# A change to a kernel

A Trainium2 kernel in raw Bass. Each change is traced through the code before it is run; then its result is given, and at the end why.

## The inputs

From the reference program:

~~~python
kernel_name = 'mk_adaln_d2_jaxref_r8_ab4df4'
~~~

The reference program's inputs, by name, type and shape:

~~~text
L0_attn_x: float32 [4, 1024, 128]
L0_attn_Wi: float32 [512, 128]
L0_attn_conv_w: float32 [256, 1, 4]
L0_attn_conv_b: float32 [256]
L0_attn_Wx: float32 [96, 256]
L0_attn_Wdt: float32 [256, 64]
L0_attn_bdt: float32 [256]
L0_attn_A_log: float32 [256, 16]
L0_attn_Dp: float32 [256]
L0_attn_Wo: float32 [128, 256]
L0_ffn_router_w: float32 [8, 128]
L0_ffn_w_gate: float32 [8, 256, 128]
L0_ffn_w_up: float32 [8, 256, 128]
L0_ffn_w_down: float32 [8, 128, 256]
L0_c: float32 [4, 128]
L0_wmod: float32 [128, 768]
L1_attn_W_in: float32 [128, 772]
L1_attn_conv_w: float32 [512, 4]
L1_attn_conv_b: float32 [512]
L1_attn_dt_bias: float32 [4]
L1_attn_A_log: float32 [4]
L1_attn_D: float32 [4]
L1_attn_rms_w: float32 [256]
L1_attn_W_out: float32 [256, 128]
L1_attn_ln_g: float32 [128]
L1_attn_ln_b: float32 [128]
L1_ffn_gate_w: float32 [8, 128]
L1_ffn_gate_b: float32 [8]
L1_ffn_expert_bias: float32 [8]
L1_ffn_w1: float32 [8, 128, 512]
L1_ffn_b1: float32 [8, 512]
L1_ffn_w2: float32 [8, 512, 128]
L1_ffn_b2: float32 [8, 128]
L1_c: float32 [4, 128]
L1_wmod: float32 [128, 768]
~~~

## The kernel

This version passes the check below. Parts that the changes do not touch are left out, as marked.

~~~python
from contextlib import ExitStack
import concourse.bass as bass
from concourse import mybir
ALU = mybir.AluOpType
ACT = mybir.ActivationFunctionType
F32 = mybir.dt.float32
BF16 = mybir.dt.bfloat16
F16 = mybir.dt.float16
AX = mybir.AxisListType.X
P = 128
NBATCH = 4
SEQ = 1024
TOKENS = NBATCH * SEQ
TILES = TOKENS // P
BT = SEQ // P
COL = 512
NCOL = SEQ // COL
TAPS = 4
PAD = TAPS - 1
# ... lines 20 to 26 left out
NE = 8
D_STATE = 128
HEADS = 4
HD = D_IN // HEADS
F1 = 512
CHOICES = (2, 1)
SLOTS = tuple(c * TILES + NE for c in CHOICES)
WIDTH = (3 * F0, 2 * F1 + F1 // P + P)
# ... lines 35 to 42 stand in the diff
    TOTAL = NBATCH * UNITS
    BS, CS, BUS, HS, DS, XS = 4, 5, 5, 6, 5, 3
    LEAD = 3
    on_pool = lambda g: g % UNITS % 3 == 2
# ... lines 47 to 55 left out
    CHAIN = 8
# ... lines 57 to 68 left out
    ROWS, STORE_ROWS, LOAD_ROWS, WEIGH_OUT, FIRST_MOD, LAYER1 = 3, 11, 13, 18, 12, 4
# ... lines 70 to 115 left out
    with ExitStack() as ctx:
        sb = lambda name, shape, dt=F32: ctx.enter_context(nc.sbuf_tensor("ma_" + name, shape, dt))
        sem = lambda name: m.kept.enter_context(nc.semaphore("ma_" + name))
        y_ps = ctx.enter_context(nc.psum_tensor("y_ps", [P, HALVES, COL], F32))
# ... lines 120 to 137 left out
        rows = [nc.dram_tensor(f"bc_rows{b}", (2 * N0, SEQ), F32).ap() for b in range(NBATCH)]
# ... lines 139 to 152 left out
        block = ctx.enter_context(nc.Block())
# ... lines 154 to 178 left out
        def _(sp):
            def store(b):
                sp.wait_ge(piece_read, read("low", b, NCOL - 1))
                sp.dma_start(rows[b], low[RANK:RANK + 2 * N0, :]).then_inc(stored, 16)
            def store_half(c):
                sp.wait_ge(piece_read, read("low", 0, c))
                sp.dma_start(rows[0][:, col(c)], low[RANK:RANK + 2 * N0, col(c)]).then_inc(stored, 16)
            def load_b(g):
                b, c, n = g // UNITS, half_of(g), g % N0
                if g < UNITS and n == 0:
                    sp.wait_ge(stored, 16 * (c + 1))
                elif g % UNITS == 0:
                    sp.wait_ge(stored, 16 * (b + 2))
                if g >= BS:
                    sp.wait_ge(bu_done, g - BS + 1)
                sp.dma_start(row_b[g % BS][:], rows[b][2 * n, col(c)].partition_broadcast(P)).then_inc(loaded_b[g % BS], 16)
            def load_c(g):
                b, c, n = g // UNITS, half_of(g), g % N0
                if g >= CS:
                    before = g - CS
                    sp.wait_ge(product_done, vector_products[before + 1])
                    if pool_products[before + 1]:
                        sp.wait_ge(pool_product_done, pool_products[before + 1])
                sp.dma_start(row_c[g % CS][:], rows[b][2 * n + 1, col(c)].partition_broadcast(P)
                             ).then_inc(loaded_c[g % CS], 16)
            def store_rows(b):
                sp.wait_ge(piece_read, read("back", b, 1))
                sp.dma_start(m.xs[0][b * SEQ:(b + 1) * SEQ, :].rearrange("(t p) d -> p t d", p=P), hat[:]
                             ).then_inc(m.rows_stored, 16)
# ... lines 208 to 210 left out
            def load_modulation():
                sp.wait_ge(rows_moved, 16)
                sp.dma_start(m.gate[:, 0, 0], m.mod_rows[:, 2, :].partition_broadcast(P)).then_inc(rows_moved, 16)
            def load_x(b, part, s):
                tiles = slice(part.start, part.stop)
                sp.dma_start(m.X[:, b * BT + part.start:b * BT + part.stop, :],
                             a["L0_attn_x"][b].rearrange("(t p) d -> p t d", p=P)[:, tiles, :]).then_inc(s, 16)
            def load(dst, src, s):
                sp.dma_start(dst, src).then_inc(s, 16)
# ... lines 220 to 251 left out
            def load_for_route():
                load(m.router[:], a["router_T"], m.later_loaded)
                load(m.beforeb[:], a["beforeb"], m.later_loaded)
                load(m.onesb[:], a["onesb"], m.later_loaded)
                load(m.counth[:], a["counth"].partition_broadcast(P), m.later_loaded)
# ... lines 257 to 262 stand in the diff
            def load_vectors():
                load(m.cb1[:], a["cb1"], m.later_loaded)
                load(m.dtb1[:], a["L1_attn_dt_bias"].partition_broadcast(P), m.later_loaded)
                load(m.d1[:], a["d1"], m.later_loaded)
                load(m.gate1[:], a["gate_T"], m.later_loaded)
            for g in range(TOTAL):
# ... lines 269 to 285 left out
                if g + 2 < TOTAL:
                    load_b(g + 2)
                if g > 0:
# ... lines 289 to 295 stand in the diff
                for k in taps:
                    mm = pe.matmul(bank, weights(k), m.hT[:, b, c * COL + k:c * COL + k + COL],
                                   start=(k == taps[0]), stop=(k == taps[-1]))
# ... lines 299 to 310 left out
            def make(key, bank):
                kind, b, i = key
                if kind == "turn":
# ... lines 314 to 317 left out
                    source = xn[b] if b < 2 else hat
# ... lines 319 to 402 left out
            for key in early_keys:
                bank, before = first_banks[key]
# ... lines 405 to 437 left out
        def _(act):
# ... lines 439 to 446 left out
            def read_piece(key):
                kind, b, i = key
# ... lines 449 to 492 left out
            def state_decay(g, j):
# ... lines 494 to 501 left out
                else:
                    before, side = (s - DS) // 2, (s - DS) % 2
# ... lines 504 to 616 left out
        def _(pool):
# ... lines 618 to 637 left out
            def moments(b):
                tiles = slice(b * BT, (b + 1) * BT)
# ... lines 640 to 643 left out
                before = CHAIN * b
# ... lines 645 to 696 left out
        def _(dve):
            def scan(g, j):
# ... lines 699 to 713 left out
                dst = h[g % HS][:, j, :] if on_pool(g) else d[:]
# ... lines 715 to 724 left out
            def gate(b, c):
# ... lines 726 to 733 left out
            def add_out(b, q):
                dve.wait_ge(out_done, 2 * b + q + 1)
                xs = m.X[:, b * BT + 4 * q:b * BT + 4 * q + 4, :]
                dve.tensor_tensor(xs, xs, piece[:].rearrange("p (t d) -> p t d", t=4), ALU.add).then_inc(x_done, 1)
            def count(t):
# ... lines 739 to 747 left out
            def settle():
                dve.wait_ge(prep, preps[0])
# ... lines 750 to 852 left out
            for t in range(TILES - COL // P, TILES):
                count(t)
def route(nc, a, m, layer):
    choices = CHOICES[layer]
    slots = SLOTS[layer]
    tag = f"r{layer}_"
# ... lines 859 to 864 stand in the diff
    with ExitStack() as ctx:
        sb = lambda name, shape, dt=F32: ctx.enter_context(nc.sbuf_tensor(tag + name, shape, dt))
        sem = lambda name: m.kept.enter_context(nc.semaphore(tag + name))
        ahead_ps = ctx.enter_context(nc.psum_tensor(tag + "ahead_ps", [P, TILES * NE], F32))
        total_ps = ctx.enter_context(nc.psum_tensor(tag + "total_ps", [P, TILES * NE], F32))
        R = [P, TILES, NE]
# ... lines 871 to 879 left out
        used, upto_e, start = (sb(n, [P, NE]) for n in ("used", "upto_e", "start"))
        past_tile = sb("past_tile", [1, slots, NE])
        owner = sb("owner", [1, slots])
        take_ps = ctx.enter_context(nc.psum_tensor(tag + "take_ps", [P, slots], F32))
# ... lines 884 to 887 left out
        at_spot = sb("at_spot", [P, choices, TILES, P], F16)
        in_slot = sb("in_slot", [P, choices, TILES, slots], F16)
        step, chosen_done, counted, marked, taken, split, spot_step = (
# ... lines 891 to 896 stand in the diff
            mean, var, tmp = (sb(n, [P, BT]) for n in ("mean", "var", "tmp"))
            hat_ps = [ctx.enter_context(nc.psum_tensor(f"{tag}hat_ps{i}", [P, COL], F32)) for i in range(2)]
            lg_ps = ctx.enter_context(nc.psum_tensor(tag + "lg_ps", [P, BT * NE], F32))
            moment_step, root_step, hat_done, act_hat_done, turned, written, lg_done, back_done, back_read = (
                sem(n) for n in "moment_step root_step hat_done act_hat_done turned written lg_done back_done "
                "back_read".split())
        block = ctx.enter_context(nc.Block())
        @block.tensor
        def _(pe):
            if layer == 0:
                for r in range(2):
                    pe.wait_ge(hat_done if r else act_hat_done, HALF)
                    for t in range(HALF):
                        tr = pe.transpose(hat_ps[r][:, t * P:(t + 1) * P], hat[:, r * HALF + t, :], m.ident[:])
                    tr.then_inc(turned, 1)
                for r in range(2):
                    pe.wait_ge(written, r + 1)
                    for t in range(r * HALF, (r + 1) * HALF):
                        mm = pe.matmul(lg_ps[:, t * NE:(t + 1) * NE], m.hT[:, LAST, PAD + t * P:PAD + (t + 1) * P],
                                       m.router[:], start=True, stop=True)
                mm.then_inc(lg_done, 1)
                for r in range(2):
                    for t in range(r * HALF, (r + 1) * HALF):
                        tr = pe.transpose(hat_ps[r][:, t % HALF * P:(t % HALF + 1) * P],
                                          m.hT[:, LAST, PAD + t * P:PAD + (t + 1) * P], m.ident[:])
                    tr.then_inc(back_done, 1)
            pe.wait_ge(chosen_done, done)
            flat = chosen[:].rearrange("p t e -> p (t e)")
            pe.matmul(ahead_ps[:], m.beforeb[:], flat, start=True, stop=True)
            pe.matmul(total_ps[:], m.onesb[:], flat, start=True, stop=True).then_inc(counted, 1)
            for k in range(choices):
                for t in range(TILES):
                    if t % MARK == 0:
                        g = (k * TILES + t) // MARK
                        pe.wait_ge(marked, marks + own_marks(g + 1))
                        if g in by_act:
                            pe.wait_ge(spot_step, act_marks + 2 * by_act.index(g) + 2)
                    mm = pe.matmul(take_ps[:], at_spot[:, k, t, :], in_slot[:, k, t, :], start=(k + t == 0),
                                   stop=(k == choices - 1 and t == TILES - 1))
            mm.then_inc(taken, 1)
        @block.scalar
        def _(act):
            if layer == 0:
                act.wait_ge(moment_step, 1)
                act.activation(var[:], var[:], ACT.Ln).then_inc(root_step, 1)
                act.wait_ge(root_step, 1)
                act.activation(var[:], var[:], ACT.Exp, scale=-0.5).then_inc(root_step, 1)
                act.wait_ge(moment_step, 2)
                for t in range(HALF):
                    act.activation(hat[:, t, :], m.X[:, LAST * BT + t, :], ACT.Identity, bias=tmp[:, t:t + 1],
                                   scale=var[:, t:t + 1]).then_inc(act_hat_done, 1)
                for r in range(2):
                    act.wait_ge(turned, r + 1)
                    act.activation(m.hT[:, LAST, PAD + r * COL:PAD + (r + 1) * COL], hat_ps[r][:], ACT.Identity,
                                   bias=m.shift[:, 0, 1, LAST:], scale=m.scale[:, 0, 1, LAST:]).then_inc(written, 1)
                for r in range(2):
                    act.wait_ge(back_done, r + 1)
                    act.activation(hat[:, r * HALF:(r + 1) * HALF, :], hat_ps[r][:].rearrange("p (t d) -> p t d", t=HALF),
                                   ACT.Copy).then_inc(back_read, 1)
            act.wait_ge(split, done)
            for i, g in enumerate(by_act):
                k, t0 = divmod(g * MARK, TILES)
                for t in range(t0, t0 + MARK):
                    near = act.activation(at_spot[:, k, t, :], m.counth[:], ACT.Abs, bias=spot_below[:, k, t:t + 1])
                near.then_inc(spot_step, 1)
                act.wait_ge(spot_step, act_marks + 2 * i + 1)
                group = at_spot[:, k, t0:t0 + MARK, :]
                act.activation(group, group, ACT.Relu, scale=-1.0, bias=1.0).then_inc(spot_step, 1)
        @block.vector
        def _(dve):
            steps = m.route_steps
            def step_of(ins):
                steps[0] += 1
                ins.then_inc(step, 1)
            def settle():
                dve.wait_ge(step, steps[0])
            def then(ins):
                step_of(ins)
                settle()
            def norm_last():
                tiles = slice(LAST * BT, TILES)
# ... lines 978 to 988 left out
                for t in range(HALF, BT):
                    dve.tensor_scalar(hat[:, t, :], m.X[:, LAST * BT + t, :], mean[:, t:t + 1], var[:, t:t + 1],
                                      ALU.subtract, ALU.mult).then_inc(hat_done, 1)
# ... lines 992 to 1004 left out
            if layer == 0:
                norm_last()
                choose_two(slice(0, LAST * BT))
                dve.wait_ge(lg_done, 1)
                then(dve.tensor_copy(m.logits[0][:, LAST * BT * NE:], lg_ps[:]))
# ... lines 1010 to 1015 stand in the diff
            dve.wait_ge(counted, done)
            total = total_ps[:].rearrange("p (t e) -> p t e", t=TILES)
            ahead = ahead_ps[:].rearrange("p (t e) -> p t e", t=TILES)
# ... lines 1019 to 1034 left out
            where = m.where[:, 0:choices, :]
# ... lines 1036 to 1043 left out
            for k in range(choices):
                for g in range(TILES // MARK):
                    T = slice(g * MARK, (g + 1) * MARK)
                    of = k * (TILES // MARK) + g
                    before = marks + own_marks(of)
                    A, B = [P, MARK, P], [P, MARK, slots]
                    dve.tensor_tensor(in_slot[:, k, T, :], m.counth[:, 0:slots].unsqueeze(1).broadcast_to(B),
                                      slot[:, k, T].unsqueeze(2).broadcast_to(B), ALU.is_equal).then_inc(marked, 1)
                    if of not in by_act:
# ... lines 1053 to 1059 stand in the diff
                                   upto_e[0:1, :].unsqueeze(1).broadcast_to(S), ALU.is_ge))
            then(dve.tensor_reduce(owner[:], past_tile[:], AX, ALU.add))
# ... lines 1062 to 1068 stand in the diff
                sp.dma_start(m.w[0][:], a["experts0"]).then_inc(m.late, 16)
                for dst, block in ((m.gate[:, 0, 1], 5), (m.gate[:, 1, 1], 11), (m.lng_gate[:], 12), (m.lnb_gate[:], 13)):
                    sp.dma_start(dst, m.mod_rows[:, block, :].partition_broadcast(P)).then_inc(m.late, 16)
                sp.wait_ge(back_read, 2)
                sp.dma_start(m.xs[0][LAST * SEQ:, :].rearrange("(t p) d -> p t d", p=P), hat[:]).then_inc(m.rows_stored, 16)
                sp.wait_ge(m.rows_stored, 16 * NBATCH)
            else:
                own = WIDTH[1] - P
                sp.dma_start(m.w[1][:, :, 0:own], a["experts1"]).then_inc(m.late, 16)
                sp.dma_start(m.w[1][:, :, own:], a["L1_ffn_b2"].partition_broadcast(P)).then_inc(m.late, 16)
            sp.wait_ge(m.late, LATE[layer])
def sorted_experts(nc, m, layer):
    slots = SLOTS[layer]
    FB = (F0 if layer == 0 else F1) // P
# ... lines 1083 to 1089 stand in the diff
        sem = lambda name: m.sems["so_" + name]
# ... lines 1091 to 1122 stand in the diff
                if s >= 2:
                    pe.wait_ge(ht_done, base + s - 1)
                for f in range(UP // P):
                    mm = pe.matmul(up_ps[s % 2][:, f * P:(f + 1) * P], w[s % WS][:, f * P:(f + 1) * P], xt[s % 2][:],
                                   start=True, stop=True)
                mm.then_inc(up_done, 1)
            def narrow(s):
                pe.wait_ge(ht_done, base + s + 1)
                if s >= 2:
# ... lines 1132 to 1143 stand in the diff
        @block.scalar
        def _(act):
            def read_turned(s):
                act.wait_ge(turned, base + s + 1)
                if s >= 2:
                    act.wait_ge(up_done, base + s - 1)
                act.activation(xt[s % 2][:], xt_ps[s % 2][:, 0:P], ACT.Copy).then_inc(turn_read, 1)
            def activate(s):
                act.wait_ge(up_done, base + s + 1)
                if layer == 0:
                    if s >= 2:
                        act.wait_ge(ht_done, base + s - 1)
                    act.activation(act_g[s % 2][:], up_ps[s % 2][:, 0:F0], ACT.Silu).then_inc(act_done, 1)
                else:
                    if s >= HS:
                        act.wait_ge(out_done, base + s - HS + 1)
                    for f in range(FB):
# ... lines 1161 to 1168 stand in the diff
        @block.vector
        def _(dve):
            registers = [dve.alloc_register(f"{tag}owner{i}") for i in range(READ)]
            def copy_weights(s):
                if s % READ == 0:
                    dve.load(registers, m.owner[0:1, s:s + READ])
                if s >= WS:
                    dve.wait_ge(out_read, base + s - WS + 1)
                expert = dve.snap(registers[s % READ], min_val=0, max_val=NE - 1)
                dve.tensor_copy(w[s % WS][:], m.w[layer][:, bass.ds(expert, 1), :].rearrange("p o f -> p (o f)")
                                ).then_inc(copied, 1)
            def multiply(s):
                dve.wait_ge(act_done, base + s + 1)
                if s >= HS:
                    dve.wait_ge(out_done, base + s - HS + 1)
# ... lines 1184 to 1253 stand in the diff
    GROUP, GROUPS, FETCH = 4, 2, 4
    CONV = (2, 3)
    GATHERS = (2, 2, 2, 2, 2, 2, 2, 2)
    FIRST_GATHERS = (0, 0, 2, 2, 3, 3, 3, 3)
    SILU = 6
    CS, AHEAD = 3, 4
    valid = lambda b: 0 <= b < NBATCH
# ... lines 1261 to 1301 left out
    updates = lambda T: T // BT * UPDATES + min(T % BT, UPDATES)
    upfreed = lambda T: T // BT * UPDATES + max(T % BT - 1, 0)
    states = lambda T: T // BT * UPDATES + max(T % BT, 1) - 1
    with ExitStack() as ctx:
        sb = lambda name, shape, dt=F32: ctx.enter_context(nc.sbuf_tensor("mi_" + name, shape, dt))
        two = lambda name, shape: [sb(f"{name}{i}", shape) for i in range(2)]
        sem = lambda name: m.kept.enter_context(nc.semaphore("mi_" + name))
# ... lines 1309 to 1315 left out
        fetched_rows = [[sb(f"y{i}_{k}", [P, GROUP, P]) for k in range(2)] for i in range(FETCH)]
# ... lines 1317 to 1319 left out
        outs = two("outs", [P, BT, P])
# ... lines 1321 to 1323 left out
        xdt, xdd, S = (two(n, [P, HEADS, HD]) for n in ("xdt", "xdd", "S"))
# ... lines 1325 to 1330 left out
        rows = [nc.dram_tensor(f"cs_rows{b}", (BT * HEADS, P), F32).ap() for b in range(NBATCH)]
# ... lines 1332 to 1336 left out
        R = [P, TILES, NE]
# ... lines 1338 to 1345 left out
        (piece_done, piece_read, silu_done, conv_step, combined, small, hats_done, n10_var, n10_rstd, n10_xn,
         ln_var, ln_rstd, ln_shift, ln_applied, n11_var, n11_rstd, n11_xn, added,
         dt_done, dtv_done, dt_step, soft_done, dA_done, sums_done, cum_done, exps_done, dtl_done,
         g_done, gm_done, row_read, row_stored, cdec_done, rel_done, dec_done, tr_done, xdt_done, xdd_done, bt_done, cts_done, m_done,
# ... lines 1350 to 1357 stand in the diff
        tiles = lambda b: slice(b * BT, (b + 1) * BT)
        four = lambda t: t.unsqueeze(1).broadcast_to(H4)
        spread = lambda v: v.unsqueeze(2).broadcast_to([P, HEADS, HD])
        flat = lambda t: t[:].rearrange("p h d -> p (h d)")
        heads = lambda ps: ps.rearrange("p (t h) -> p t h", h=HEADS)
        def wait(engine, semaphore, count):
            if count > 0:
                engine.wait_ge(semaphore, count)
        @block.sync
        def _(sp):
            def store_rows(n):
                sp.wait_ge(row_read, n + 1)
                sp.dma_start(rows[n], row_sb[:]).then_inc(row_stored, 16)
            def load_rows(T):
                b, t = divmod(T, BT)
                if t == 0:
                    sp.wait_ge(row_stored, 16 * (b + 1))
                before = T - CS
                if before >= 0:
                    sp.wait_ge(rel_done, before + 1)
                    if before % BT > 0:
                        sp.wait_ge(cdec_done, states(before) + 1)
# ... lines 1380 to 1389 stand in the diff
            for b in ROUNDS:
                for s in range(BT):
                    T = b * BT + s
                    if s == 6 and valid(b + 1):
                        store_rows(b + 1)
                    for t in {5: (), 6: (8, 9, 10), 7: ()}.get(s, (s + 3,)):
                        later = b * BT + t
                        if 0 <= later < TILES:
# ... lines 1398 to 1403 stand in the diff
                G, k, t = n * GROUPS + i // (2 * GROUP), i // GROUP % 2, i % GROUP
# ... lines 1405 to 1411 stand in the diff
                x = m.X[:, tiles(n), :]
                pool.tensor_tensor(x, x, m.lnb_gate[:, n, :].unsqueeze(1).broadcast_to([P, BT, P]), ALU.add
                                   ).then_inc(added, 1)
# ... lines 1415 to 1435 left out
            for b in ROUNDS:
                sent = 0
# ... lines 1438 to 1451 left out
        def _(pe):
            def piece(key):
# ... lines 1454 to 1456 left out
                kind, n = key[:2]
                if kind in ("n10", "n11"):
                    r = key[2]
                    pe.wait_ge(n10_xn if kind == "n10" else n11_xn, BT * n + (r + 1) * GROUP)
                    for t in range(GROUP):
                        mm = pe.transpose(bank[:, t * P:(t + 1) * P], m.rows[:, n * BT + r * GROUP + t, :], m.ident[:])
                elif kind in ("back10", "back11"):
                    r = key[2]
                    pe.wait_ge(piece_read, read("n10" if kind == "back10" else "n11", n, r))
# ... lines 1466 to 1515 left out
            def outputs(T):
# ... lines 1517 to 1523 left out
                for h in range(HEADS):
                    dst = y_ps[T % 2][h % 2 * HD:(h % 2 + 1) * HD, h // 2 * P:(h // 2 + 1) * P]
# ... lines 1526 to 1598 left out
        def _(act):
            def read_piece(key):
                i = place[key]
                bank = pre[i % 2]
                kind, n = key[:2]
# ... lines 1604 to 1612 left out
                else:
# ... lines 1614 to 1616 left out
                    dst = (raw[j - 2][:, PAD + c * COL:PAD + (c + 1) * COL] if kind == "raw" else
# ... lines 1618 to 1641 left out
            def enter(n):
                act.wait_ge(piece_read, read("x", n, 1, 1))
                act.wait_ge(conv_step, convolved(n) + 2 * TAPS)
                for j in (2, 3, 0, 1):
                    xs = xbc[n % 2][j]
                    act.activation(xs[:], xs[:], ACT.Silu, bias=m.cb1[:, j:j + 1]).then_inc(silu_done, 1)
            def gate(n):
# ... lines 1649 to 1753 left out
        def _(dve):
# ... lines 1755 to 1758 left out
            def settle():
                dve.wait_ge(small, steps[0])
            def combine(n, g):
                G = n * GROUPS + g
                dve.wait_ge(fetched[G % FETCH], 16 * 2 * GROUP * (G // FETCH + 1))
                y0, y1 = fetched_rows[G % FETCH]
                for t in range(GROUP):
                    step(dve.tensor_scalar(y1[:, t, :], y1[:, t, :], m.weight[:, 1, G * GROUP + t:G * GROUP + t + 1], None,
                                           ALU.mult))
                settle()
                for t in range(GROUP):
                    step(dve.scalar_tensor_tensor(y0[:, t, :], y0[:, t, :],
                                                  m.weight[:, 0, G * GROUP + t:G * GROUP + t + 1], y1[:, t, :],
                                                  ALU.mult, ALU.add))
                settle()
                step(dve.tensor_tensor(y0[:], y0[:], m.gate[:, 0, 1, n, :].unsqueeze(1).broadcast_to([P, GROUP, P]),
                                       ALU.mult))
                settle()
                x = m.X[:, G * GROUP:(G + 1) * GROUP, :]
                dve.tensor_tensor(x, x, y0[:], ALU.add).then_inc(combined, 1)
            def moments(source, norm, ready, part=range(BT)):
                own = slice(part[0], part[-1] + 1)
# ... lines 1781 to 1798 left out
            def convolve(n, k):
                for q, j in enumerate(CONV):
                    src, dst, tap = raw[q][:, k:k + SEQ], xbc[n % 2][j], m.tap1[:, j, k:k + 1]
# ... lines 1802 to 1807 left out
            def convolve_half(c, k):
                for q, j in enumerate(CONV):
                    src, dst = raw[q][:, c * COL + k:c * COL + k + COL], xbc[0][j][:, col(c)]
# ... lines 1811 to 1855 left out
            def new_state(T):
# ... lines 1857 to 1863 left out
                else:
                    dve.wait_ge(s_done, updates(T))
                    for h in range(HEADS):
                        ins = dve.scalar_tensor_tensor(new[:, h, :], old[:, h, :], elast[b % 2][:, t, h:h + 1],
                                                       added_ps[:, h, :], ALU.mult, ALU.add)
                    ins.then_inc(s_done, 1)
            def gate(T):
# ... lines 1871 to 1953 left out
            dve.wait_ge(combined, 2 * GROUPS)
            moments(m.X[:, tiles(1), :], "n10", n10_var)
            normalize(1, "n10", n10_rstd, normed(1), n10_xn)
            for b in ROUNDS:
                for s in range(BT):
# ... lines 1959 to 1989 left out
                    if s == 3:
                        if valid(b - 1):
                            shift_norm(b - 1)
                        if valid(b + 2):
                            dve.wait_ge(combined, (b + 3) * GROUPS)
# ... lines 1995 to 2002 left out
                    if s == 6:
                        if valid(b + 1):
                            last_steps(b + 1)
                        if valid(b - 1):
                            dve.wait_ge(x_done, b)
# ... lines 2008 to 2010 left out
def build(nc, a, out):
    with ExitStack() as ctx:
        sb = lambda name, shape, dt=F32: ctx.enter_context(nc.sbuf_tensor(name, shape, dt))
        m = Memory()
        m.X = sb("X", [P, TILES, P])
        m.stats = sb("stats", [P, TILES, 6])
        m.hT = sb("hT", [P, NBATCH, PAD + SEQ])
        m.ident = sb("ident", [P, P])
        m.tri = sb("tri", [P, P])
        m.ones = sb("ones", [P, P])
        m.count = sb("count", [P, P])
        m.counth = sb("counth", [P, P], F16)
# ... lines 2023 to 2028 stand in the diff
            m.onehot.append(sb(f"onehot{layer}", [P, CHOICES[layer], TILES, NE]))
            m.mx.append(sb(f"mx{layer}", [P, CHOICES[layer], TILES]))
        choices_kept(0)
# ... lines 2032 to 2037 stand in the diff
        m.scale = sb("scale", [P, 2, 2, NBATCH])
        m.gate = sb("gate", [P, 2, 2, NBATCH, P])
        m.wc1 = sb("wc1", [P, TAPS, D_IN])
# ... lines 2041 to 2046 left out
        m.negA1 = sb("negA1", [P, HEADS])
        m.d1 = sb("d1", [P, HALVES])
        m.wout1 = sb("wout1", [P, HALVES, P])
        m.lng_gate = sb("lng_gate", [P, NBATCH, P])
# ... lines 2051 to 2058 stand in the diff
        m.late = ctx.enter_context(nc.semaphore("late"))
        m.rows_stored = ctx.enter_context(nc.semaphore("rows_stored"))
        m.later_loaded = ctx.enter_context(nc.semaphore("later_loaded"))
        layer0 = ctx.enter_context(ExitStack())
# ... lines 2063 to 2071 left out
        m.wo0 = sb0("wo0", [P, HALVES, P])
        m.router = sb0("router", [P, NE])
        m.sems = {}
        for name in SORTED_SEMS.split():
# ... lines 2076 to 2081 stand in the diff
        m.w = [sb0("w0", [P, NE, WIDTH[0]]), None]
        route(nc, a, m, 0)
        sorted_experts(nc, m, 0)
        layer0.close()
        choices_kept(1)
        late = lambda name, shape: ctx.enter_context(nc.sbuf_tensor(name, shape, F32, side="right"))
        m.rows = late("rows", [P, TILES, P])
        middle(nc, m)
# ... lines 2090 to 2096 stand in the diff
    from concourse.bass_utils import run_bass_kernel_spmd
    def laid(name, f=lambda v: v):
        return np.ascontiguousarray(f(np.asarray(inputs[name])))
    T = lambda v: v.T
# ... lines 2101 to 2103 left out
    def experts0():
        gate, up, down = (np.asarray(inputs["L0_ffn_w_" + n]).transpose(0, 2, 1) for n in ("gate", "up", "down"))
        down = down.reshape(NE, F0 // P, P, P).transpose(2, 0, 1, 3).reshape(P, NE, F0)
        return np.ascontiguousarray(np.concatenate([gate.transpose(1, 0, 2), up.transpose(1, 0, 2), down], axis=2))
# ... lines 2108 to 2113 left out
    arrays = {
# ... lines 2115 to 2125 left out
        arrays[short] = laid(name, lambda v: v.reshape(-1, P).T)
    for name in ("L0_attn_A_log L1_attn_W_in L1_attn_dt_bias L1_attn_A_log L1_attn_W_out L1_attn_ln_g "
                 "L1_attn_ln_b L1_ffn_gate_b L1_ffn_expert_bias").split():
        arrays[name] = laid(name)
    arrays["L1_ffn_b2"] = laid("L1_ffn_b2")
    arrays["d1"] = laid("L1_attn_D", lambda v: np.repeat(v, HD).reshape(HALVES, P).T)
    arrays["ident"] = np.eye(P, dtype=np.float32)
    arrays["tri"] = np.triu(np.ones((P, P), np.float32))
    arrays["beforeb"] = np.triu(np.ones((P, P)), 1).astype(mybir.dt.np(BF16))
# ... lines 2135 to 2146 stand in the diff
~~~

## The check

Each version is built for the chip and then run in the instruction-level simulator with its race detector on. The run must end, and the outputs must be finite and agree with the reference within bounds. A version can fail by a data race, a semaphore race, a deadlock, NaN or inf, wrong values, a read of memory that it has not written, or a refusal by the build. The simulator fills memory that was never written with NaN and refuses most reads of bytes that still belong to an earlier tile.

## Change 1, to the kernel above

~~~diff
--- before.py
+++ after.py
@@ -35,8 +35,8 @@
 LATE = (80, 112)
 class Memory:
     pass
-SORTED_SEMS = ("copied turned turn_read up_done act_done ht_done out_done out_read fetched0 fetched1 fetched2 "
-               "fetched3 fetched4 fetched5 fetched6 fetched7 stored0 stored1")
+LANDED = 12
+SORTED_SEMS = "copied turned turn_read up_done act_done ht_done out_done out_read stored0 stored1"
 ROUTE_SEMS = "step chosen_done counted marked taken split spot_step"
 def mamba(nc, a, m):
     UNITS = 2 * N0
@@ -257,6 +257,7 @@
                 load(m.ids[:], a["ids"], m.later_loaded)
             def load_for_layer1():
                 load(m.tri[:], a["tri"], m.later_loaded)
+                load(m.marks1[:], a["marks1"], m.later_loaded)
                 load(m.tap1[:], a["tap1"], m.later_loaded)
                 load(m.wz1[:], a["L1_attn_W_in"][:, 0:D_IN], m.later_loaded)
                 load(m.wdt1[:], a["L1_attn_W_in"][:, D_IN + COL:D_IN + COL + HEADS], m.later_loaded)
@@ -289,7 +290,7 @@
                     load_c(g)
             store_rows(NBATCH - 2)
             sp.wait_ge(m.rows_stored, 16 * (NBATCH - 1))
-            sp.wait_ge(m.later_loaded, 16 * 13)
+            sp.wait_ge(m.later_loaded, 16 * 14)
         @block.tensor
         def _(pe):
             def project(bank, weights, b, c, taps):
@@ -859,6 +860,7 @@
     LAST = NBATCH - 1
     HALF = BT // 2
     MARK = 8
+    ids = m.ids if layer == 0 else m.marks1
     groups = choices * TILES // MARK
     by_act = [g for g in range(groups) if (g % 3 > 0 if layer == 0 else g % 2 == 1)]
     own_marks = lambda g: sum(2 if q in by_act else 3 for q in range(g))
@@ -891,6 +893,9 @@
             m.sems["ro_" + n] for n in ROUTE_SEMS.split())
         done, marks, act_marks = layer + 1, *m.marks_before
         m.marks_before = (marks + own_marks(groups), act_marks + 2 * len(by_act))
+        if layer == 1:
+            upper, unused, token = (sb(n, [P, slots]) for n in ("upper", "unused", "token"))
+            beyond = sb("beyond", [P, 1])
         if layer == 0:
             hat = sb("hat", [P, BT, P])
             ex = sb("ex", R)
@@ -1010,6 +1015,7 @@
                 choose_two(slice(LAST * BT, TILES))
                 dve.tensor_tensor(chosen[:], onehot[:, 0], onehot[:, 1], ALU.add).then_inc(chosen_done, 1)
             else:
+                step_of(dve.tensor_scalar(beyond[:], m.marks1[:, TILES // 2:TILES // 2 + 1], float(TOKENS // 2 - 1), None, ALU.add))
                 then(dve.tensor_tensor(lg, lg, m.gb1[:, 0, :].unsqueeze(1).broadcast_to(R), ALU.add))
                 first_of_max(lg, 0, slice(0, TILES))
                 dve.tensor_copy(chosen[:], onehot[:, 0]).then_inc(chosen_done, 1)
@@ -1053,7 +1059,7 @@
                         dve.tensor_tensor(at_spot[:, k, T, :], m.counth[:].unsqueeze(1).broadcast_to(A),
                                           spot[:, k, T].unsqueeze(2).broadcast_to(A), ALU.is_equal).then_inc(marked, 1)
                     dve.wait_ge(marked, before + 1)
-                    dve.tensor_tensor(in_slot[:, k, T, :], in_slot[:, k, T, :], m.ids[:, T].unsqueeze(2).broadcast_to(B),
+                    dve.tensor_tensor(in_slot[:, k, T, :], in_slot[:, k, T, :], ids[:, T].unsqueeze(2).broadcast_to(B),
                                       ALU.mult).then_inc(marked, 1)
             S = [1, slots, NE]
             then(dve.tensor_tensor(past_tile[:], m.count[0:1, 0:slots].unsqueeze(2).broadcast_to(S),
@@ -1062,7 +1068,15 @@
             then(dve.tensor_scalar(owner[:], owner[:], float(NE - 1), None, ALU.min))
             then(dve.tensor_copy(m.owner[:, 0:slots], owner[:]))
             dve.wait_ge(taken, done)
-            then(dve.tensor_scalar(m.take[:, 0:slots], take_ps[:], float(TOKENS // 2), None, ALU.add))
+            if layer == 0:
+                then(dve.tensor_scalar(m.take[:, 0:slots], take_ps[:], float(TOKENS // 2), None, ALU.add))
+            else:
+                step_of(dve.tensor_scalar(upper[:], take_ps[:], 0.0, None, ALU.is_gt))
+                step_of(dve.tensor_scalar(unused[:], take_ps[:], 0.0, None, ALU.is_equal))
+                settle()
+                then(dve.scalar_tensor_tensor(token[:], take_ps[:], float(TOKENS // 2), upper[:], ALU.add, ALU.subtract))
+                step_of(dve.tensor_copy(m.take[:, 0:slots], token[:]))
+                then(dve.scalar_tensor_tensor(m.put[:], unused[:], beyond[:], token[:], ALU.mult, ALU.add))
         @block.sync
         def _(sp):
             if layer == 0:
@@ -1083,7 +1097,10 @@
     UP = 2 * F0 if layer == 0 else F1
     width = WIDTH[layer]
     GROUP, READ = 4, 8
-    ROWS, AHEAD, WS, HS = 8, 4, 7, 3
+    ROWS, AHEAD, WS, HS = 8 if layer == 0 else LANDED, 4, 7, 3
+    SENT, BEHIND, RINGS = 12, 7, 3
+    used = slots if layer == 0 else slots - 1
+    row = P if layer == 0 else 3 * P
     tag = f"s{layer}_"
     with ExitStack() as ctx:
         sb = lambda name, shape, dt=F32: ctx.enter_context(nc.sbuf_tensor(tag + name, shape, dt))
@@ -1091,32 +1108,55 @@
         base = layer * SLOTS[0]
         ps = lambda name: [ctx.enter_context(nc.psum_tensor(f"{tag}{name}{i}", [P, COL], F32)) for i in range(2)]
         xt_ps, up_ps, out_ps = ps("xt_ps"), ps("up_ps"), ps("out_ps")
-        rows = [sb(f"rows{i}", [P, P]) for i in range(ROWS)]
-        outs = [sb(f"outs{i}", [P, GROUP, P]) for i in range(2)]
+        rows = [sb(f"rows{i}", [P, row]) for i in range(ROWS)]
+        outs = [sb(f"outs{i}", [P, GROUP, P] if layer == 0 else [P, P]) for i in range(2 if layer == 0 else SENT)]
         xt = [sb(f"xt{i}", [P, P]) for i in range(2)]
         act_g = [sb(f"act_g{i}", [P, F0]) for i in range(2)] if layer == 0 else None
         ht = [sb(f"ht{i}", [P, FB * P]) for i in range(HS)]
         w = [sb(f"w{i}", [P, width]) for i in range(WS)]
         copied, turned, turn_read, up_done, act_done, ht_done, out_done, out_read = (
             sem(n) for n in "copied turned turn_read up_done act_done ht_done out_done out_read".split())
-        fetched = [sem(f"fetched{i}") for i in range(ROWS)]
+        fetched, before = m.landed, list(m.landings)
+        landed = lambda s: 16 * (before[s % ROWS] + s // ROWS + 1)
+        for s in range(used):
+            m.landings[s % ROWS] += 1
         stored = [sem(f"stored{i}") for i in range(2)]
+        if layer == 1:
+            summed = m.kept.enter_context(nc.semaphore(tag + "summed"))
+            sent = [m.kept.enter_context(nc.semaphore(f"{tag}sent{i}")) for i in range(RINGS)]
         block = ctx.enter_context(nc.Block())
         @block.gpsimd
         def _(pool):
-            pool.wait_ge(m.rows_stored, 16 * NBATCH * (layer + 1))
-            for s in range(slots):
+            def fetch(s):
                 if s >= AHEAD:
                     pool.wait_ge(turned, base + s - AHEAD + 1)
-                pool.indirect_dma_start(rows[s % ROWS][:], None, m.xs[layer], bass.IndirectOffsetOnAxis(
+                if layer == 1 and s >= ROWS:
+                    pool.wait_ge(summed, s - ROWS + 1)
+                source = m.xs[0] if layer == 0 else m.xs[1].rearrange("t k d -> t (k d)")
+                pool.indirect_dma_start(rows[s % ROWS][:], None, source, bass.IndirectOffsetOnAxis(
                     ap=m.take[:, s:s + 1], axis=0)).then_inc(fetched[s % ROWS], 16)
+            def send(s):
+                pool.wait_ge(summed, s + 1)
+                pool.indirect_dma_start(m.out, bass.IndirectOffsetOnAxis(ap=m.put[:, s:s + 1], axis=0),
+                                        outs[s % SENT][:], None).then_inc(sent[s // GROUP % RINGS], 16)
+            if layer == 0:
+                pool.wait_ge(m.rows_stored, 16 * NBATCH)
+                for s in range(used):
+                    fetch(s)
+            else:
+                pool.wait_ge(m.rows_stored, 16 * NBATCH * 4)
+                for s in range(used + BEHIND):
+                    if s < used:
+                        fetch(s)
+                    if s >= BEHIND:
+                        send(s - BEHIND)
         @block.tensor
         def _(pe):
             def turn(s):
-                pe.wait_ge(fetched[s % ROWS], 16 * ((base + s) // ROWS + 1))
+                pe.wait_ge(fetched[s % ROWS], landed(s))
                 if s >= 2:
                     pe.wait_ge(turn_read, base + s - 1)
-                pe.transpose(xt_ps[s % 2][:, 0:P], rows[s % ROWS][:], m.ident[:]).then_inc(turned, 1)
+                pe.transpose(xt_ps[s % 2][:, 0:P], rows[s % ROWS][:, 0:P], m.ident[:]).then_inc(turned, 1)
             def widen(s):
                 pe.wait_ge(copied, base + s + 1)
                 pe.wait_ge(turn_read, base + s + 1)
@@ -1132,12 +1172,16 @@
                     pe.wait_ge(out_read, base + s - 1)
                 for f in range(FB):
                     mm = pe.matmul(out_ps[s % 2][:, 0:P], ht[s % HS][:, f * P:(f + 1) * P],
-                                   w[s % WS][:, UP + f * P:UP + (f + 1) * P], start=(f == 0), stop=(f == FB - 1))
+                                   w[s % WS][:, UP + f * P:UP + (f + 1) * P], start=(f == 0),
+                                   stop=(layer == 0 and f == FB - 1))
+                if layer == 1:
+                    mm = pe.matmul(out_ps[s % 2][:, 0:P], m.ones[0:1, :], w[s % WS][0:1, 2 * F1 + FB:2 * F1 + FB + P],
+                                   start=False, stop=True)
                 mm.then_inc(out_done, 1)
-            for i in range(slots + 3):
-                if i < slots:
+            for i in range(used + 3):
+                if i < used:
                     turn(i)
-                if 1 <= i < slots + 1:
+                if 1 <= i < used + 1:
                     widen(i - 1)
                 if i >= 3:
                     narrow(i - 3)
@@ -1161,8 +1205,8 @@
                         ins = act.activation(ht[s % HS][:, f * P:(f + 1) * P], up_ps[s % 2][:, f * P:(f + 1) * P],
                                              ACT.Relu, bias=w[s % WS][:, 2 * F1 + f:2 * F1 + f + 1])
                     ins.then_inc(ht_done, 1)
-            for i in range(slots + 1):
-                if i < slots:
+            for i in range(used + 1):
+                if i < used:
                     read_turned(i)
                 if i >= 1:
                     activate(i - 1)
@@ -1184,70 +1228,46 @@
                 dve.tensor_tensor(ht[s % HS][:], up_ps[s % 2][:, F0:2 * F0], act_g[s % 2][:], ALU.mult
                                   ).then_inc(ht_done, 1)
             def read_out(s):
-                g, t = s // GROUP, s % GROUP
-                if t == 0 and g >= 2:
-                    dve.wait_ge(stored[g % 2], 16 * (base // (2 * GROUP) + g // 2))
-                dve.wait_ge(out_done, base + s + 1)
-                dst = outs[g % 2][:, t, :]
                 if layer == 0:
-                    dve.tensor_copy(dst, out_ps[s % 2][:, 0:P]).then_inc(out_read, 1)
+                    g, t = s // GROUP, s % GROUP
+                    if t == 0 and g >= 2:
+                        dve.wait_ge(stored[g % 2], 16 * (g // 2))
+                    dve.wait_ge(out_done, base + s + 1)
+                    dve.tensor_copy(outs[g % 2][:, t, :], out_ps[s % 2][:, 0:P]).then_inc(out_read, 1)
                 else:
-                    dve.wait_ge(copied, base + s + 1)
-                    dve.tensor_tensor(dst, out_ps[s % 2][:, 0:P], w[s % WS][:, 2 * F1 + FB:2 * F1 + FB + P], ALU.add
+                    if s >= SENT and s % GROUP == 0:
+                        dve.wait_ge(sent[s // GROUP % RINGS], 16 * GROUP * (s // SENT))
+                    dve.wait_ge(out_done, base + s + 1)
+                    dve.wait_ge(fetched[s % ROWS], landed(s))
+                    dve.tensor_tensor(outs[s % SENT][:], out_ps[s % 2][:, 0:P], rows[s % ROWS][:, 2 * P:3 * P], ALU.mult
                                       ).then_inc(out_read, 1)
+            def finish(s):
+                dst = outs[s % SENT][:]
+                dve.wait_ge(out_read, base + s + 1)
+                dve.tensor_tensor(dst, dst, rows[s % ROWS][:, P:2 * P], ALU.add).then_inc(summed, 1)
             copy_weights(0)
             copy_weights(1)
-            for i in range(slots + 4):
-                if layer == 0 and 1 <= i < slots + 1:
+            for i in range(used + 4):
+                if layer == 0 and 1 <= i < used + 1:
                     multiply(i - 1)
                 if i >= 4:
                     read_out(i - 4)
-                if i + 2 < slots:
+                if i + 2 < used:
                     copy_weights(i + 2)
+                if layer == 1 and i >= 4:
+                    finish(i - 4)
         @block.sync
         def _(sp):
-            for g in range(slots // GROUP):
-                sp.wait_ge(out_read, base + (g + 1) * GROUP)
-                sp.dma_start(m.ys[layer][g * GROUP * P:(g + 1) * GROUP * P, :].rearrange("(q p) d -> p q d", p=P),
-                             outs[g % 2][:]).then_inc(stored[g % 2], 16)
-            for r in range(2):
-                sp.wait_ge(stored[r], 16 * ((base + slots) // (2 * GROUP)))
-def combine(nc, m):
-    GROUP = 4
-    GROUPS = TILES // GROUP
-    BUFFERS = 4
-    with ExitStack() as ctx:
-        sb = lambda name, shape, dt=F32: ctx.enter_context(nc.sbuf_tensor("c1_" + name, shape, dt))
-        sem = lambda name: m.kept.enter_context(nc.semaphore("c1_" + name))
-        y = [sb(f"y{i}", [P, GROUP, P]) for i in range(BUFFERS)]
-        fetched, before = m.rows_fetched, m.fetches
-        x_done, stored = sem("x_done"), sem("stored")
-        block = ctx.enter_context(nc.Block())
-        @block.gpsimd
-        def _(pool):
-            for g in range(GROUPS):
-                if g >= BUFFERS:
-                    pool.wait_ge(x_done, 2 * (g - BUFFERS + 1))
-                for t in range(g * GROUP, (g + 1) * GROUP):
-                    pool.indirect_dma_start(y[g % BUFFERS][:, t % GROUP, :], None, m.ys[1], bass.IndirectOffsetOnAxis(
-                        ap=m.where[:, 0, t:t + 1], axis=0)).then_inc(fetched[g % BUFFERS], 16)
-        @block.vector
-        def _(dve):
-            for g in range(GROUPS):
-                dve.wait_ge(fetched[g % BUFFERS], before + 16 * GROUP * (g // BUFFERS + 1))
-                ys = y[g % BUFFERS]
-                tiles = slice(g * GROUP, (g + 1) * GROUP)
-                dve.tensor_tensor(ys[:], ys[:], m.gate[:, 1, 1, g // 2, :].unsqueeze(1).broadcast_to([P, GROUP, P]),
-                                  ALU.mult).then_inc(x_done, 1)
-                dve.wait_ge(x_done, 2 * g + 1)
-                dve.tensor_tensor(m.X[:, tiles, :], m.X[:, tiles, :], ys[:], ALU.add).then_inc(x_done, 1)
-        @block.sync
-        def _(sp):
-            for g in range(GROUPS):
-                sp.wait_ge(x_done, 2 * g + 2)
-                sp.dma_start(m.out[g // 2, g % 2 * COL:(g % 2 + 1) * COL, :].rearrange("(t p) d -> p t d", p=P),
-                             m.X[:, g * GROUP:(g + 1) * GROUP, :]).then_inc(stored, 16)
-            sp.wait_ge(stored, 16 * GROUPS)
+            if layer == 0:
+                for g in range(slots // GROUP):
+                    sp.wait_ge(out_read, base + (g + 1) * GROUP)
+                    sp.dma_start(m.ys[g * GROUP * P:(g + 1) * GROUP * P, :].rearrange("(q p) d -> p q d", p=P),
+                                 outs[g % 2][:]).then_inc(stored[g % 2], 16)
+                for r in range(2):
+                    sp.wait_ge(stored[r], 16 * (slots // (2 * GROUP)))
+            else:
+                for r in range(RINGS):
+                    sp.wait_ge(sent[r], 16 * sum(s // GROUP % RINGS == r for s in range(used)))
 def middle(nc, m):
     ROUNDS = range(NBATCH + 2)
     UPDATES = BT - 1
@@ -1350,8 +1370,9 @@
          st_done, s_done, y_done, yd_done, yg_done, yq_done, sq_done, o_done, rms_var, rms_rstd, rms_done, lg_done, lg_read,
          x_done, below_done, ex_done) = (sem(n) for n in names)
         cs_loaded = [sem(f"cs_loaded{i}") for i in range(CS)]
-        fetched = [sem(f"fetched{i}") for i in range(FETCH)]
-        m.rows_fetched, m.fetches = fetched, 16 * 2 * GROUP * (TILES // GROUP // FETCH)
+        fetched = m.landed[LANDED - FETCH:]
+        for r in range(FETCH):
+            m.landings[LANDED - FETCH + r] += 2 * GROUP * (TILES // GROUP // FETCH)
         block = ctx.enter_context(nc.Block())
         col = lambda c: slice(c * COL, (c + 1) * COL)
         tok = lambda T: slice(T % BT * P, (T % BT + 1) * P)
@@ -1380,10 +1401,16 @@
                 sp.dma_start(cs[T % CS][:].rearrange("p h l -> p (h l)"),
                              rows[b][t * HEADS:(t + 1) * HEADS, :].rearrange("h l -> (h l)").partition_broadcast(P)
                              ).then_inc(cs_loaded[T % CS], 16)
+            of_batch = lambda n, k: m.xs[1][n * SEQ:(n + 1) * SEQ, k, :].rearrange("(t p) d -> p t d", p=P)
             def store_normed(n):
                 sp.wait_ge(piece_read, read("back11", n, 1))
-                sp.dma_start(m.xs[1][n * SEQ:(n + 1) * SEQ, :].rearrange("(t p) d -> p t d", p=P),
-                             m.rows[:, tiles(n), :]).then_inc(m.rows_stored, 16)
+                sp.dma_start(of_batch(n, 0), m.rows[:, tiles(n), :]).then_inc(m.rows_stored, 16)
+            def store_x(n):
+                sp.wait_ge(x_done, n + 1)
+                sp.dma_start(of_batch(n, 1), m.X[:, tiles(n), :]).then_inc(m.rows_stored, 16)
+            def store_gate(n):
+                sp.dma_start(of_batch(n, 2), m.gate[:, 1, 1, n, :].unsqueeze(1).broadcast_to([P, BT, P])
+                             ).then_inc(m.rows_stored, 16)
             store_rows(0)
             for T in range(CS):
                 load_rows(T)
@@ -1398,6 +1425,10 @@
                             load_rows(later)
                     if s == 4 and valid(b - 2):
                         store_normed(b - 2)
+                    if s == 4 and valid(b):
+                        store_gate(b)
+                    if s == 6 and valid(b - 1):
+                        store_x(b - 1)
         @block.gpsimd
         def _(pool):
             def gather(n, i):
@@ -1405,7 +1436,7 @@
                 if i % (2 * GROUP) == 0:
                     wait(pool, combined, G - FETCH + 1)
                 T = G * GROUP + t
-                pool.indirect_dma_start(fetched_rows[G % FETCH][k][:, t, :], None, m.ys[0], bass.IndirectOffsetOnAxis(
+                pool.indirect_dma_start(fetched_rows[G % FETCH][k][:, t, :], None, m.ys, bass.IndirectOffsetOnAxis(
                     ap=m.where[:, k, T:T + 1], axis=0)).then_inc(fetched[G % FETCH], 16)
             def add_bias(n):
                 pool.wait_ge(n10_xn, BT * (n + 1))
@@ -2023,6 +2054,7 @@
         m.beforeb = sb("beforeb", [P, P], BF16)
         m.onesb = sb("onesb", [P, P], BF16)
         m.ids = sb("ids", [P, TILES], F16)
+        m.marks1 = sb("marks1", [P, TILES], F16)
         m.logits, m.onehot, m.mx = [], [], []
         def choices_kept(layer):
             m.logits.append(sb(f"logits{layer}", [P, TILES * NE]))
@@ -2032,6 +2064,7 @@
         m.count128 = sb("count128", [P, TILES])
         m.where = sb("where", [P, 2, TILES], mybir.dt.uint32)
         m.take = sb("take", [P, max(SLOTS)], mybir.dt.uint32)
+        m.put = sb("put", [P, SLOTS[1]], mybir.dt.uint32)
         m.weight = sb("weight", [P, 2, TILES])
         m.owner = sb("owner", [1, max(SLOTS)], mybir.dt.int32)
         m.shift = sb("shift", [P, 2, 2, NBATCH])
@@ -2051,8 +2084,8 @@
         m.lnb_gate = sb("lnb_gate", [P, NBATCH, P])
         m.gate1 = sb("gate1", [P, NE])
         m.gb1 = sb("gb1", [P, 2, NE])
-        m.xs = [nc.dram_tensor(f"xs{layer}", (TOKENS, P), F32).ap() for layer in range(2)]
-        m.ys = [nc.dram_tensor(f"ys{layer}", (SLOTS[layer] * P, P), F32).ap() for layer in range(2)]
+        m.xs = [nc.dram_tensor("xs0", (TOKENS, P), F32).ap(), nc.dram_tensor("xs1", (TOKENS, 3, P), F32).ap()]
+        m.ys = nc.dram_tensor("ys", (SLOTS[0] * P, P), F32).ap()
         m.mod_rows = nc.dram_tensor("mod_rows", (NBATCH, 14, P), F32).ap()
         m.out = out
         m.kept = ctx
@@ -2076,6 +2109,8 @@
             m.sems["so_" + name] = ctx.enter_context(nc.semaphore("so_" + name))
         for name in ROUTE_SEMS.split():
             m.sems["ro_" + name] = ctx.enter_context(nc.semaphore("ro_" + name))
+        m.landed = [ctx.enter_context(nc.semaphore(f"landed{i}")) for i in range(LANDED)]
+        m.landings = [0] * LANDED
         m.route_steps = [0]
         m.marks_before = (0, 0)
         mamba(nc, a, m)
@@ -2090,7 +2125,6 @@
         m.w[1] = late("w1", [P, NE, WIDTH[1]])
         route(nc, a, m, 1)
         sorted_experts(nc, m, 1)
-        combine(nc, m)
 def kernel(**inputs):
     import numpy as np
     import concourse.bacc as bacc
@@ -2135,12 +2169,14 @@
     arrays["onesb"] = np.ones((P, P)).astype(mybir.dt.np(BF16))
     arrays["count"] = np.arange(P, dtype=np.float32)
     arrays["counth"] = np.arange(P).astype(mybir.dt.np(F16))
+    tokens = np.arange(TOKENS)
+    arrays["marks1"] = (tokens - TOKENS // 2 + (tokens >= TOKENS // 2)).astype(mybir.dt.np(F16)).reshape(TILES, P).T.copy()
     arrays["ids"] = np.arange(-TOKENS // 2, TOKENS // 2).astype(mybir.dt.np(F16)).reshape(TILES, P).T.copy()
     nc = bacc.Bacc("TRN2", target_bir_lowering=False, num_devices=1)
     aps = {}
     for name, v in arrays.items():
         aps[name] = nc.dram_tensor("in_" + name, v.shape, mybir.dt.from_np(v.dtype), kind="ExternalInput").ap()
-    out = nc.dram_tensor("out", (NBATCH, SEQ, P), F32, kind="ExternalOutput").ap()
+    out = nc.dram_tensor("out", (TOKENS + P, P), F32, kind="ExternalOutput").ap()
     build(nc, aps, out)
     r = run_bass_kernel_spmd(nc, [{"in_" + k: v for k, v in arrays.items()}], core_ids=[0])
-    return r.results[0]["out"]
+    return r.results[0]["out"][:TOKENS].reshape(NBATCH, SEQ, P)
~~~

### Trace

1. Hunks in order.
 - Names: `LANDED = 12`; eight `fetched` names leave `SORTED_SEMS`.
 - mamba: loads `m.marks1`; `later_loaded` 13 to 14.
 - route: `ids` chosen by layer; tiles `upper`, `unused`, `token`, `beyond`; new arithmetic for `m.take` and `m.put`.
 - sorted_experts: layer 1 uses 39 slots, rows of 384 floats, 12 row buffers, 12 `outs`, semaphores `summed` and `sent0..2`, a bias matmul, multiply and add on DVE, and a scatter to `m.out`.
 - `combine` removed.
 - middle: `fetched` becomes `landed[8:12]`; new `store_x` and `store_gate`.
 - build and host: `xs1` is (4096, 3, 128), one `ys`, `out` has 4224 rows.

2. Are marks exact and initialised? `marks1` holds -2048..-1 for tokens 0..2047 and 1..2048 above, all integers that F16 holds. Its load is the fourteenth on `later_loaded`, and sp ends mamba on `16 * 14`. Route 1 reads it much later. Intermediate waits on that semaphore, if any, are in left-out lines.

3. Do the indices decode? Mark -2048 gives upper 0 and token 0. Mark 1 gives 1+2048-1 = 2048; mark 2048 gives 4095. An empty spot gives token 2048, a legal row for `take`. `beyond` at partition p is (p+1)+2047 = 2048+p, so `put` is 4096+p, at most 4223, inside 4224 rows. `upper` and `unused` are settled before `token`; `token` is settled before both readers; `beyond` is settled by the following `then`. Each operation has at most one PSUM input, and `beyond` is a [P, 1] scalar.

4. Does dropping slot 39 lose tokens? Eight experts with 4096 tokens fill at most 32 + 8*127/128 = 39.94 tiles, hence at most 39. The remainder of the slot assignment is left out but unchanged. `used = slots - 1` covers 0..38.

5. `landed` counts. Layer 0 adds 72/8 = 9 to each of entries 0..7. Middle adds 2*4*(8//4) = 16 to entries 8..11, whose waits `16 * 2 * GROUP * (G // FETCH + 1)` start at zero, correctly, since layer 0 never touches these. Layer 1 slot 0 waits 16*10, slot 8 waits 16*17, slot 38 (entry 2) waits 16*(9+3+1) = 208; slots 2, 14, 26, 38 make four landings. The counts match.

6. Can two landings mix? `fetch(12)` waits `summed` 1; `finish(0)` follows `read_out(0)`, which waited for landing 0, and the transpose had to precede `out_done`. Only one fetch per semaphore is outstanding. In layer 0, `fetch(8)` waits `turned` 5. The same waits close reuse of `rows`, because its last reader is `finish` in layer 1 and the transpose in layer 0.

7. Middle stores. `of_batch(n, k)` is [P, 8, 128] for k 0, 1, 2, disjoint rows of 128 floats. `store_x(b-1)` runs in rounds 1..4 and waits `x_done` b, the value DVE awaits at step 6 before reading the same batch. Could this block sp into a cycle? In round b, step 6, `store_rows(b+1)` and loads 8, 9, 10 come first; step 7 issues no load. Work for batch b-1 needs no later load, and the next round's first loads are already issued. No cycle shows in the printed lines.

8. Gate rows: `m.gate[:, 1, 1]` landed under `m.late` in route 0. The broadcast is a DMA source, which the Trainium skill's DMA page allows to repeat. `rows_stored` totals 4 + 4 + 4 + 4 = 16 DMAs, 256, equal to `16 * NBATCH * 4`. X, gate and `m.rows` all outlive middle.

9. Bias matmul. Stationary `m.ones[0:1, :]` is [1,128]; moving is w columns 1028..1155 of width 1156. Output is the same 128 columns, `start=False`, so it adds. `widen(s)` waited `copied`, so the bias exists; reuse of w waits `out_read` of slot s-7, after `out_done`. The writing of `m.ones` is left out; the name and its siblings indicate ones. The removed DVE wait on `copied` went with its reader.

10. DVE result: (y + b) times columns 2P:3P, then plus P:2P, which are gate and x in the stored order. That equals the removed `combine`. `finish` waits `out_read` s+1, closing the same-engine dependency; `summed` fires on its completion, and pool waits it before sending.

11. `outs` reuse and rings. Slot 12 waits `sent[0]` 64: sends 0..3. Send 12 cannot exist before that wait. Slot 24 waits 128: 0..3 and 12..15. Slot 36 waits 192. The final sp waits use 15, 12 and 12 sends. Each count is the full total issued so far on its ring, so no early increment can fill it.

12. Deadlock? At pool s=12: `fetch` needs `turned` 9 and `summed` 1, then `send(5)` needs `summed` 6, which requires `turn(8)`, already fetched. At s=38, `send(31)` needs fetches to 34. `read_out(24)` needs sends to 15, long issued when fetch 24 is. The tail s=39..45 sends 32..38. Progress holds.

13. Scatter into `m.out`. Real tokens appear once, so their rows never collide. Spare rows 4096+p are distinct within one DMA, as the skill's DMA page requires. Across DMAs, can they collide? Partly filled slots and wholly empty slots both write 4096+p, and sends s and s+1 have no completion wait between them. The skill says that two DMAs on one queue are not ordered. The bytes are sliced off by `[:TOKENS]`, so the values cannot be harmed. Whether the detector reports overlapping data-dependent scatter rows in DRAM is not fixed by any printed line; this remains the open risk.

14. Space in layer 1: rows grow 18432-4096, outs 6144-4096, about 16 KiB. Large residents are w1 36992, w copies 32368, X 16384, rows 16384, hT 16432, gate 8192, ht 6144. With the new buffers this is near 157 KB plus small tiles, well below 208 KiB. Middle gains only 224 bytes.

15. Weighing: counts, indices, buffer reuse and progress all close. The riskiest new access is the scatter to `m.out`; `put` keeps real rows unique and `sent` protects its sources, while the discarded rows overlap unordered. The forecast is a pass, with a DRAM race report as the main alternative.

Verdict before the run: it passes the check (chance of passing: 66 in 100).

### Result

The version failed with a data race.

~~~text
RaceCondition: Single-core race (core 0)
WRITE(out) without proper synchronization with prior op WRITE(out) that updates s1_sent1 to 16, but this WRITE only waited on s1_sent1 >= 0. Both are SDMA packets (numbered per (queue, engine) ring, over the whole run, in the order their producers registered them): prior is packet #152 on SWDGE queue 0 (qPoolDynamic) engine 8; current is packet #160 on SWDGE queue 0 (qPoolDynamic) engine 8: same ring (engine 8), but no packet from #152 up to (not including) #160 carries DMB or WB, and a bit on the later packet itself orders nothing before it. Remedy: DMB or WB on the earlier packet (or one bet [cut]
Prior Instruction I-13200 :  PL DMACopy out=[dt.float32@out_set:[[128, 4224], [1, 128]]] in=[dt.float32@s1_outs4_set:[[128, 128], [1, 128]], dt.uint32@put_set+4:[[40, 128], [1, 1]], R[Pool_last_index_13198]] queue=qPoolDynamic mode=Copy oob_is_err=True cce_op=AluOpType.bypass single_packet=False ant_dge_precooked=False  update:S[s1_sent1]+=16
Current Instruction I-13236 :  PL DMACopy out=[dt.float32@out_set:[[128, 4224], [1, 128]]] in=[dt.float32@s1_outs8_set:[[128, 128], [1, 128]], dt.uint32@put_set+8:[[40, 128], [1, 1]], R[Pool_last_index_13234]] queue=qPoolDynamic mode=Copy oob_is_err=True cce_op=AluOpType.bypass single_packet=False ant_dge_precooked=False  update:S[s1_sent2]+=16
~~~

## Trying a fix

Step 13 found it: prior send 4 (`put_set+4`, `s1_sent1`) and current send 8 (`put_set+8`, updating `s1_sent2`) write the same spare row of `out`; the wait on `s1_sent1` is 0. The remedy text is cut. Any two sends can collide, so each must await its predecessor.

~~~diff
--- before.py
+++ after.py
@@ -1137,4 +1137,7 @@
                     ap=m.take[:, s:s + 1], axis=0)).then_inc(fetched[s % ROWS], 16)
             def send(s):
+                if s > 0:
+                    last = s - 1
+                    pool.wait_ge(sent[last // GROUP % RINGS], 16 * (GROUP * (last // SENT) + last % GROUP + 1))
                 pool.wait_ge(summed, s + 1)
                 pool.indirect_dma_start(m.out, bass.IndirectOffsetOnAxis(ap=m.put[:, s:s + 1], axis=0),
~~~

Each send waits for every increment issued so far on its predecessor's semaphore: send 8 waits `sent[1]` for 64, send 14 waits `sent[0]` for 96. Thus writes to spare rows land one after another, transitively. The awaited send is already issued and needs nothing later, so no cycle arises. No space or index changes. A miscount could stall pool, but the cases recount correctly; a fault hidden behind this race is the main risk. Chance of passing: 88 in 100.

The patched version passed the check.

The run confirms that the sends no longer race in the check's simulator (no chip run). The patch cures the fault for the check, with more order than needed: it also serialises sends whose rows are all real, giving up their overlap and holding back the fetches that pool issues behind them. "Any two sends can collide" is too strong, since a full slot writes no spare row; so is "each must await its predecessor", since distinct spare rows would also do.

## Why change 1 failed

The rule comes from the Trainium skill's DMA page: a queue does not order the writes of two DMAs, and what a kernel author has is a wait on the first one's completion semaphore. Before the change, `combine` stored `m.X` to `m.out` in disjoint ranges of tokens, so its unwaited stores shared no row.

A chip run would keep its result by the code. Only rows from 4096 up overlap, `[:TOKENS]` discards them, nothing reads them on the device, and real tokens keep their own rows.

On a chip. Only the checker objects to this; by the code and the pages no harm to the result on a chip follows (not run).

The trace in hindsight. Step 13 found the overlap and the missing wait, but weighed them by the use of the rows and left them as an open risk: "The bytes are sliced off by `[:TOKENS]`, so the values cannot be harmed." That settles the values, but the check also fails a version for two unordered writes to the same DRAM bytes, used or not.

The step called the detector's view "not fixed by any printed line". The check's text names data races on its own, apart from wrong values, and the step had itself cited the rule that one queue does not order two DMAs. Only whether two slots in flight are empty at one partition depends on the data. With eight experts whose last slots are normally part filled, such pairs were to be expected.

Step 15 then ranked the race below a pass. Step 2 calls the load of `marks1` the fourteenth on `later_loaded`, which is false: `load_for_layer1` issues those of `tap1`, `wz1` and `wdt1` after it. The wait for all fourteen covers it all the same. Steps 3, 5 and 11 hold, and so does the byte sum of step 14. The patched version still writes shared spare rows, but each send after the first waits for the one before it.

To carry over. When a scatter sends padding entries to dump rows, check that the rows differ between DMAs in flight as well as within one DMA, or that a completion wait orders those DMAs. The detector judges unordered writes even where the host discards the bytes.
